# A change to a kernel

A Trainium2 kernel in raw Bass. Each change is traced through the code before it is run; then its result is given, and at the end why.

## The inputs

From the reference program:

~~~python
kernel_name = 'mk_adaln_d1_jaxref_r8_79fd5a'
_drawn_inputs = setup_inputs
def setup_inputs(seed: int=0):
    np.random.seed(seed)
    _w = jnp.asarray
    def _L0_attn_setup():
        import jax, jax.numpy as jnp
        import numpy as np
        B, S, E = (2, 256, 128)
        H, W_SIZE = (16, 128)
        D = E // H
        key = jax.random.key(seed)
        ks = jax.random.split(key, 7)
        std = 1.0 / np.sqrt(E)
        return {'x': jax.random.normal(ks[0], (B, S, E), dtype=jnp.float32), 'Wq': jax.random.normal(ks[1], (E, E), dtype=jnp.float32) * std, 'bq': jax.random.normal(ks[2], (E,), dtype=jnp.float32) * std, 'Wk': jax.random.normal(ks[3], (E, E), dtype=jnp.float32) * std, 'bk': jax.random.normal(ks[4], (E,), dtype=jnp.float32) * std, 'Wv': jax.random.normal(ks[5], (E, E), dtype=jnp.float32) * std, 'bv': jax.random.normal(ks[6], (E,), dtype=jnp.float32) * std}
    _L0_attn_in = _L0_attn_setup()
    def _L0_ffn_setup():
        import jax, jax.numpy as jnp
        import numpy as np
        D_MODEL = 128
        N_EXPERTS = 8
        TOP_K = 2
        FFN_HIDDEN = 4 * D_MODEL
        key = jax.random.key(seed)
        ks = jax.random.split(key, 6)
        def xavier(k, shape):
            fan_in, fan_out = (shape[-2], shape[-1])
            lim = jnp.sqrt(6.0 / (fan_in + fan_out))
            return jax.random.uniform(k, shape, jnp.float32, -lim, lim)
        x = jax.random.normal(ks[0], (4, 256, D_MODEL), jnp.float32)
        w_gate = xavier(ks[1], (N_EXPERTS, D_MODEL))
        W1 = xavier(ks[2], (N_EXPERTS, D_MODEL, FFN_HIDDEN))
        b1 = jnp.zeros((N_EXPERTS, FFN_HIDDEN), jnp.float32)
        W2 = xavier(ks[3], (N_EXPERTS, FFN_HIDDEN, D_MODEL))
        b2 = jnp.zeros((N_EXPERTS, D_MODEL), jnp.float32)
        return {'x': x, 'w_gate': w_gate, 'W1': W1, 'b1': b1, 'W2': W2, 'b2': b2}
    _L0_ffn_in = _L0_ffn_setup()
    _L0_c = _w((lambda *s: np.random.randn(*s).astype(np.float32) * 0.05)(32, 128))
    _L0_wmod = _w((lambda *s: np.random.randn(*s).astype(np.float32) * 0.05)(128, 6 * 128) * 128 ** (-0.5))
    _d = {'L0_attn_x': _L0_attn_in['x'], 'L0_attn_Wq': _L0_attn_in['Wq'], 'L0_attn_bq': _L0_attn_in['bq'], 'L0_attn_Wk': _L0_attn_in['Wk'], 'L0_attn_bk': _L0_attn_in['bk'], 'L0_attn_Wv': _L0_attn_in['Wv'], 'L0_attn_bv': _L0_attn_in['bv'], 'L0_ffn_w_gate': _L0_ffn_in['w_gate'], 'L0_ffn_W1': _L0_ffn_in['W1'], 'L0_ffn_b1': _L0_ffn_in['b1'], 'L0_ffn_W2': _L0_ffn_in['W2'], 'L0_ffn_b2': _L0_ffn_in['b2'], 'L0_c': _L0_c, 'L0_wmod': _L0_wmod}
    _x0 = _d['L0_attn_x']
    _d['L0_attn_x'] = jax.random.normal(jax.random.fold_in(jax.random.key(seed), 1), (32, 256, 128), dtype=_x0.dtype)
    del _x0
    return _d
def setup_inputs(seed=0):
    import zlib
    import numpy as np
    out = dict(_drawn_inputs(seed))
    spreads = {'L0_ffn_b1': (0.0, 0.764), 'L0_ffn_b2': (0.0, 0.611)}
    factors = {'L0_attn_bq': 8.0, 'L0_attn_bk': 8.0, 'L0_attn_bv': 8.0}
    for name, (base, spread) in spreads.items():
        noise = np.random.default_rng([zlib.crc32(name.encode()), seed]).standard_normal(out[name].shape)
        drawn = base * np.exp(spread * noise) if base else spread * noise
        out[name] = jnp.asarray(drawn.astype(out[name].dtype))
    for name, factor in factors.items():
        out[name] = (out[name] * factor).astype(out[name].dtype)
    return out
~~~

## The kernel

This version passes the check below. Parts that the changes do not touch are left out, as marked.

~~~python
from contextlib import ExitStack
import concourse.bass as bass
from concourse import mybir
P = 128
F32 = mybir.dt.float32
F32R = mybir.dt.float32r
BF16 = mybir.dt.bfloat16
I32 = mybir.dt.int32
ALU = mybir.AluOpType
ACT = mybir.ActivationFunctionType
AX_X = mybir.AxisListType.X
NB, S, E = 32, 256, 128
H, D = 16, 8
TOK = NB * S
WINDOW = 128
NBLK = S // WINDOW
HG = 4
GB = H // HG
CB = 2
CG = CB * GB
CT = CB * S
NT = CT // P
CHUNKS = NB // CB
GROUPS = CHUNKS * CG
R = S // H
C = S // R
CQ = C // 4
BODY = 2 * CG
BODIES = GROUPS // BODY
LAG = 16
SLOT = 32
SHIFT = 3 * D
NV = D + 1
EPS = 1e-5
MASKED = -1.0e30
U32 = mybir.dt.uint32
NE, TOPK = 8, 2
HID = 512
HC = HID // P
EXP = 2 * HID + HC + E
ROW = E + 2
TR = 256
REGION = TOK + TR
STEPS = -(-(TOPK * TOK + NE * (TR - 1)) // (4 * TR)) * 4
SU = 4
TAB_STEPS = 18
DVE_BIAS, DVE_SILU, DVE_WEIGHTS, DVE_MOD = 9, 21, 31, 51
def after(eng, sem, count):
    if not isinstance(count, int) or count > 0:
        eng.wait_ge(sem, count)
def live(i, n):
    return not isinstance(i, int) or 0 <= i < n
def over_groups(eng, slot):
    for g in range(BODY):
        slot(0, g)
    with eng.Fori(1, BODIES - 1) as it:
        for g in range(BODY):
            slot(it, g)
    for g in range(BODY):
        slot(BODIES - 1, g)
    for g in range(LAG):
        slot(BODIES, g)
NEWTON = 3
RSTD_STEPS = 3 + 3 * NEWTON
def rsqrt_guess(dve, sem, done, out, var, half):
    dve.tensor_scalar(half, var, EPS, None, ALU.add).then_inc(sem, 1)
    dve.wait_ge(sem, done + 1)
    dve.tensor_scalar(out.bitcast(I32), half.bitcast(I32), 1, None, ALU.logical_shift_right).then_inc(sem, 1)
    dve.wait_ge(sem, done + 2)
    dve.tensor_scalar(out.bitcast(I32), out.bitcast(I32), -1.0, float(0x5F3759DF - 2 ** 31), ALU.mult, ALU.add).then_inc(sem, 1)
def rsqrt_newton(dve, sem, done, k, out, half, tmp):
    done = done + 3 + 3 * k
    dve.wait_ge(sem, done)
    dve.tensor_tensor(tmp, out, out, ALU.mult).then_inc(sem, 1)
    dve.wait_ge(sem, done + 1)
    dve.scalar_tensor_tensor(out=tmp, in0=tmp, scalar=0.5, in1=half, op0=ALU.mult, op1=ALU.mult).then_inc(sem, 1)
    dve.wait_ge(sem, done + 2)
    dve.scalar_tensor_tensor(out=out, in0=tmp, scalar=-1.5, in1=out, op0=ALU.add, op1=ALU.mult).then_inc(sem, 1)
def over_steps(eng, step):
    bodies = STEPS // SU
    for u in range(SU):
        step(0, u)
    with eng.Fori(1, bodies - 1) as it:
        for u in range(SU):
            step(it, u)
    for u in range(SU):
        step(bodies - 1, u)
    step(bodies, 0)
def build(nc, x, wq, bq, wk, bk, wv, bv, w_gate, w1, b1, w2, b2, cond, wmod, out):
    with ExitStack() as ctx:
        def sb(name, shape, dt=F32):
            return ctx.enter_context(nc.sbuf_tensor(name, shape, dt))
        def passing(scope, name, shape, dt=F32):
            return scope.enter_context(nc.sbuf_tensor(name, shape, dt))
        def psum(name):
            return ctx.enter_context(nc.psum_tensor(name, [P, 512], F32))
        def sem(name):
            return ctx.enter_context(nc.semaphore(name))
        def dram(name, shape):
            return nc.dram_tensor(name, shape, F32, kind="Internal").ap()
# ... lines 101 to 109 left out
        pB = psum("pB")
        ident = sb("ident", [P, P])
# ... lines 112 to 144 left out
        nshift = sb("nshift", [P, 4, GB, HG, NBLK], F32R)
        nshiftT = sb("nshiftT", [HG * NBLK, 2, P], F32R)
# ... lines 147 to 260 left out
        s_nm = sem("s_nm")
        s_tm = sem("s_tm")
        s_tmcp = sem("s_tmcp")
        s_m = [sem("s_m0"), sem("s_m1")]
# ... lines 265 to 270 left out
        s_tocp = sem("s_tocp")
        s_mk = sem("s_mk")
        s_mkcp = sem("s_mkcp")
# ... lines 274 to 333 left out
        NLD = 8
        def hid_bank(r, c):
            bank = (pS1, pS2)[r][c // 2]
            return bank[:, (c % 2) * TR:(c % 2 + 1) * TR]
        def apart(eng, sem, count):
            if not isinstance(count, int):
                count = eng.to_reg(count)
                eng.wait_ge(s_ld, 16 * NLD)
            after(eng, sem, count)
# ... lines 343 to 346 left out
        def rows_of(ap, i, n=1):
            return ap[bass.ds(i, n)]
        @block.sync
        def _(sp):
# ... lines 351 to 358 left out
            def load_x_at(t, par):
                apart(sp, s_xn, NT * (t - 1))
                sp.dma_start(x_in[:, par, :, :].rearrange("p (b k) e -> p b k e", b=CB),
                             rows_of(x_tok, CB * t, CB).rearrange("b p k e -> p b k e")).then_inc(s_x[par], 16)
# ... lines 363 to 380 left out
            def store_v(u):
                apart(sp, s_v, u + 1)
                sp.dma_start(rows_of(v_rows, u).rearrange("o (a p) e -> p (o a) e", p=P),
                             v_tok[:, :, :]).then_inc(s_vst, 16)
            def load_v(u, par):
                apart(sp, s_pv, CG * (u - 1))
                apart(sp, s_mk, CB * (u - 1))
                apart(sp, s_vst, 16 * (u + 1))
                heads = rows_of(v_rows, u).rearrange("o t e -> (o t e)").rearrange(
                    "(h k p d) -> k p h d", k=NBLK, p=P, d=D)
                for k in range(NBLK):
                    sp.dma_start(v_slot[:, par, k, :, :, 0:D].rearrange("p g h d -> p (g h) d"),
                                 heads[k]).then_inc(s_vr, 16)
            def spread_q(u, par):
                apart(sp, s_q, CQ * (u + 1))
                apart(sp, s_s2, CG * HG * (u - 1))
                for h in range(HG):
                    rows = slice(SLOT * h, SLOT * h + SLOT)
                    sp.dma_start(q_diag[rows, par, :, h, :].bitcast(F32),
                                 q_pack[rows, :, :].bitcast(F32)).then_inc(s_qb, 16)
# ... lines 401 to 404 left out
            def slot(it, g):
                G, T, s = BODY * it + g, 2 * it + g // CG, g % CG
                par = (g // CG) % 2
                if s == 2 and live(T + 2, CHUNKS):
                    load_x_at(T + 2, par)
                if live(G - 1, GROUPS):
                    apart(sp, s_tmcp, G)
                    gp = (g - 1) % BODY
                    for h in range(HG):
                        row = SLOT * h + SHIFT
                        sp.dma_start(
                            q_diag[row:row + 1, gp // CG, gp % CG, h, :].bitcast(F32).rearrange("o (k i) -> o k i", k=NBLK),
                            nshiftT[NBLK * h:NBLK * h + NBLK, (g - 1) % 2, :].bitcast(F32)).then_inc(s_m[(g - 1) % 2], 16)
                if s == 1 and live(T + 1, CHUNKS) and live(T, CHUNKS):
                    store_v(T + 1)
                if s == 4 and live(T + 1, CHUNKS) and live(T, CHUNKS):
                    load_v(T + 1, 1 - par)
                if s == 5 and live(T + 1, CHUNKS) and live(T, CHUNKS):
                    spread_q(T + 1, 1 - par)
                if g % GB == 2 and live(GB * it + g // GB - 2, NB):
                    B = GB * it + g // GB - 2
                    apart(sp, s_h2, B)
                    sp.dma_start(cs_all[:, :, :], rows_of(mod_rows, B)[:, 3:5, :].broadcast_to([P, 2, E])).then_inc(s_cs, 16)
                if g % GB == 1:
                    B = GB * it + g // GB
# ... lines 430 to 439 left out
            def B_par(g):
                return (g // GB) % 2
# ... lines 442 to 447 left out
            def tile_load(it, u):
                st = SU * it + u
                if not live(st, STEPS):
                    return
                row = sp.value_load(table[0:1, 0, bass.ds(st, 1)], min_val=0, max_val=NE * REGION - TR)
                apart(sp, s_yout, NBLK * (st - SU + 1))
                sp.dma_start(xs[:, u, :, :],
                             x_expert[bass.ds(row, TR)].rearrange("(a p) w -> p a w", p=P)).then_inc(s_xs[u], 16)
            over_steps(sp, tile_load)
            sp.wait_ge(s_ysc, 16 * NBLK * STEPS)
            def last_load(t, r, n):
                apart(sp, s_fs[r], 16 * n)
                for k in range(TOPK):
                    sp.dma_start(fin_y[:, r, k, :, :],
                                 y_token[k * TOK:(k + 1) * TOK].rearrange("(t a p) e -> t p a e", a=NT, p=P)[
                                     bass.ds(t, 1)].rearrange("t p a e -> p (t a) e")).then_inc(s_fl[r], 16)
                sp.dma_start(fin_x[:, r, :, :].rearrange("p (b k) e -> p b k e", b=CB),
                             rows_of(x_mid_tok, CB * t, CB).rearrange("b p k e -> p b k e")).then_inc(s_fl[r], 16)
                sp.dma_start(fin_gb[:, r, :, :], rows_of(mod_rows, CB * t, CB)[:, 5, :].rearrange(
                    "(o b) e -> o b e", o=1).broadcast_to([P, CB, E])).then_inc(s_fl[r], 16)
            def last_store(t, r):
                apart(sp, s_fc, t + 1)
                sp.dma_start(rows_of(out_tok, CB * t, CB).rearrange("b p k e -> p b k e"),
                             fin_x[:, r, :, :].rearrange("p (b k) e -> p b k e", b=CB)).then_inc(s_fs[r], 16)
            last_load(0, 0, 0)
            with sp.Fori(0, CHUNKS // 2 - 1) as it:
                last_load(2 * it + 1, 1, it)
                last_store(2 * it, 0)
                last_load(2 * it + 2, 0, it + 1)
                last_store(2 * it + 1, 1)
            last_load(CHUNKS - 1, 1, CHUNKS // 2 - 1)
            last_store(CHUNKS - 2, 0)
            last_store(CHUNKS - 1, 1)
            for r in range(2):
                sp.wait_ge(s_fs[r], 16 * CHUNKS // 2)
        @block.gpsimd
        def _(pool):
            pool.memset(c_in[:, :], 0.0).then_inc(s_pool0, 1)
            pool.memset(bias_lhs[:, :, :, :], 0.0).then_inc(s_pool0, 1)
            pool.memset(q_diag[:, :, :, :, :].bitcast(F32).rearrange("p a g h i -> p (a g h i)"), 0.0).then_inc(s_pool0, 1)
            pool.memset(ident[:, :], 0.0).then_inc(s_pool0, 1)
            pool.memset(tri[:, :, :], 1.0).then_inc(s_pool0, 1)
            pool.memset(neg[:, :, :], 0.0).then_inc(s_pool0, 1)
            pool.memset(nfloor[:, :], 0.0).then_inc(s_pool0, 1)
            pool.memset(v_slot[:, :, :, :, :, :].rearrange("p a k g h d -> p (a k g h d)"), 0.0).then_inc(s_pool0, 1)
            pool.iota(row_id[:, :], pattern=[[0, 1]], base=0, channel_multiplier=1).then_inc(s_pool0, 1)
            pool.wait_ge(s_pool0, 9)
            pool.memset(v_slot[:, :, :, :, :, D:D + 1].rearrange("p a k g h d -> p (a k g h) d"), 1.0).then_inc(s_pool0, 1)
            pool.affine_select(out=ident[:, :], in_=ident[:, :], compare_op=ALU.not_equal, fill=1.0, base=0,
                               pattern=[[-1, P]], channel_multiplier=1).then_inc(s_pool0, 1)
            pool.affine_select(out=tri[:, 0, :], in_=tri[:, 0, :], compare_op=ALU.is_ge, fill=0.0, base=0,
                               pattern=[[-1, P]], channel_multiplier=1).then_inc(s_pool0, 1)
            pool.affine_select(out=tri[:, 1, :], in_=tri[:, 1, :], compare_op=ALU.is_ge, fill=0.0, base=-1,
                               pattern=[[1, P]], channel_multiplier=-1).then_inc(s_pool0, 1)
# ... lines 502 to 507 left out
            pool.wait_ge(s_pool0, 16)
            pool.tensor_copy(identb[:, :], ident[:, :]).then_inc(s_pool0, 1)
            pool.tensor_copy(before_b[:, :], tri[:, 1, :]).then_inc(s_pool0, 1)
            pool.memset(ones_b[:, :], 1.0).then_inc(s_pool0, 1)
# ... lines 512 to 525 left out
            def slot(it, g):
                G, T, s = BODY * it + g, 2 * it + g // CG, g % CG
                par = (g // CG) % 2
                if live(G - 2, GROUPS):
# ... lines 530 to 546 left out
                if g % GB == 3 and live(GB * it + g // GB - 1, NB):
                    B = GB * it + g // GB - 1
                    b = (g // GB - 1) % 2
                    apart(pool, s_mkcp, B + 1)
                    apart(pool, s_e, B + 1)
                    for k in range(NBLK):
# ... lines 553 to 555 left out
                    apart(pool, s_f1, NBLK * (B + 1))
                    apart(pool, s_tocp, GB * (B + 1))
                    rows = o_rows[:, b, :, :, :].rearrange("p k h v -> p (k h v)")
                    pool.tensor_tensor(rows, rows, o_tmp[:, :, :, :].rearrange("p k h v -> p (k h v)"),
                                       ALU.add).then_inc(s_f2, 1)
                if g % GB == 0 and live(GB * it + g // GB - 2, NB):
                    B = GB * it + g // GB - 2
# ... lines 563 to 596 left out
            def scatter_y(it, u):
                st = SU * it + u - 1
                if not live(st, STEPS):
                    return
                apart(pool, s_yout, NBLK * (st + 1))
                apart(pool, s_dest, st + 1)
                apart(pool, s_ysc, 16 * NBLK * st)
                for k in range(NBLK):
                    pool.indirect_dma_start(y_token[:, :], bass.IndirectOffsetOnAxis(ap=dest[:, (u - 1) % SU, k:k + 1], axis=0),
                                            y_out[:, (u - 1) % 2, k, :], None).then_inc(s_ysc, 16)
            over_steps(pool, scatter_y)
            def last_gate(t, r):
                apart(pool, s_fa, t + 1)
                y = fin_y[:, r, 0, :, :].rearrange("p (b k) e -> p b k e", b=CB)
                pool.tensor_tensor(y, y, fin_gb[:, r, :, :].unsqueeze(2).broadcast_to([P, CB, NBLK, E]),
                                   ALU.mult).then_inc(s_fb, 1)
            with pool.Fori(0, CHUNKS // 2) as it:
                last_gate(2 * it, 0)
                last_gate(2 * it + 1, 1)
        @block.vector
        def _(dve):
            dve0 = [0]
            def step(ins):
                dve0[0] += 1
                ins.then_inc(s_dve0, 1)
                dve.wait_ge(s_dve0, dve0[0])
# ... lines 623 to 657 left out
            for n in range(2):
                view = pP[0][:, n * P:(n + 1) * P].rearrange("p (c d) -> p c d", d=D)
                scale = float(D) ** -0.5 if n == 0 else 1.0
                step(dve.memset(w_slot[:, n, :, SHIFT:SLOT], 0.0))
                for part in range(3):
# ... lines 663 to 685 left out
            def layer_stats(t, par, n):
                dve.wait_ge(s_x[par], 16 * (n + 1))
                after(dve, s_aggr, NT * t)
                for a in range(NT):
                    dve.bn_stats(stats[:, a, :], x_in[:, par, a, :]).then_inc(s_stats, 1)
            def layer_mean(t):
                apart(dve, s_stats, NT * (t + 1))
                apart(dve, s_off, t)
                for a in range(NT):
                    dve.bn_aggr(mean_var[:, a, :], stats[:, a, :]).then_inc(s_aggr, 1)
            def layer_guess(t):
                dve.wait_ge(s_aggr, NT * (t + 1))
                after(dve, s_xn, NT * t)
                rsqrt_guess(dve, s_rstd, RSTD_STEPS * t, rstd[:, :], mean_var[:, :, 1], half_var[:, :])
            def layer_newton(t, k):
                rsqrt_newton(dve, s_rstd, RSTD_STEPS * t, k, rstd[:, :], half_var[:, :], r_tmp[:, :])
            def layer_offset(t):
                dve.wait_ge(s_rstd, RSTD_STEPS * (t + 1))
                dve.scalar_tensor_tensor(out=mean_off[:, :], in0=mean_var[:, :, 0], scalar=-1.0, in1=rstd[:, :],
                                         op0=ALU.mult, op1=ALU.mult).then_inc(s_off, 1)
            def layer_terms(t, par, n):
                layer_stats(t, par, n)
                layer_mean(t)
                layer_guess(t)
                for k in range(NEWTON):
                    layer_newton(t, k)
                layer_offset(t)
            def values(u):
                dve.wait_ge(s_pB, (CQ + 1) * u + 1)
                after(dve, s_vst, 16 * u)
                dve.tensor_tensor(v_tok[:, :, :], pP[1][:, :].rearrange("p (a e) -> p a e", a=NT),
                                  bv_all[:, :].unsqueeze(1).broadcast_to([P, NT, E]), ALU.add).then_inc(s_v, 1)
            def pack(u, n, i, par):
# ... lines 719 to 729 left out
                dve.scalar_tensor_tensor(out=dst, in0=rounded[:, n, :, :].bitcast(F32), scalar=low_mask[:, n:n + 1],
                                         in1=pP[n][:, :].rearrange("p (c n) -> p c n", c=4),
                                         op0=ALU.mult, op1=ALU.add).then_inc(s_q if n == 0 else s_k, 1)
            def batch_stats(B, b):
                dve.wait_ge(s_fin, B + 1)
                after(dve, s_aggr2, NBLK * B)
                for k in range(NBLK):
                    dve.bn_stats(stats2[:, k, :], x_new[:, b, k, :]).then_inc(s_stats2, 1)
            def batch_mean(B):
                apart(dve, s_stats2, NBLK * (B + 1))
                apart(dve, s_off2, B)
                for k in range(NBLK):
                    dve.bn_aggr(mean_var2[:, k, :], stats2[:, k, :]).then_inc(s_aggr2, 1)
            def batch_guess(B):
                dve.wait_ge(s_aggr2, NBLK * (B + 1))
                after(dve, s_n2, NBLK * B)
                rsqrt_guess(dve, s_rstd2, RSTD_STEPS * B, rstd2[:, :], mean_var2[:, :, 1], half_var2[:, :])
            def batch_newton(B, k):
                rsqrt_newton(dve, s_rstd2, RSTD_STEPS * B, k, rstd2[:, :], half_var2[:, :], r_tmp2[:, :])
            def batch_offset(B):
                dve.wait_ge(s_rstd2, RSTD_STEPS * (B + 1))
                dve.scalar_tensor_tensor(out=mean_off2[:, :], in0=mean_var2[:, :, 0], scalar=-1.0, in1=rstd2[:, :],
                                         op0=ALU.mult, op1=ALU.mult).then_inc(s_off2, 1)
            def take_logits(B):
                dve.wait_ge(s_lg, B + 1)
                dve.tensor_copy(logits[:, :, :].rearrange("p k x -> p (k x)"), pO[:, S:S + NBLK * NE]).then_inc(s_lgc, 1)
            def largest(B):
                apart(dve, s_lgc, B + 1)
                for k in range(NBLK):
                    dve.max(top[:, k, :], logits[:, k, :]).then_inc(s_mx, 1)
            def largest_at(B):
                apart(dve, s_mx, NBLK * (B + 1))
                for k in range(NBLK):
                    dve.max_index(top_at[:, k, :], top[:, k, :], logits[:, k, :]).then_inc(s_ix, 1)
                after(dve, s_eg, B)
                dve.tensor_tensor(top_arg[:, :, :], top[:, :, :], top[:, :, 0:1].broadcast_to([P, NBLK, NE]),
                                  ALU.subtract).then_inc(s_ein, 1)
                dve.wait_ge(s_ix, NBLK * (B + 1))
                dve.tensor_copy(top_atf[:, :, :], top_at[:, :, 0:TOPK]).then_inc(s_ixf, 1)
            def mark_chosen(B):
                dve.wait_ge(s_ixf, B + 1)
                for k in range(NBLK):
                    dve.tensor_tensor(chosen[:, k, :, :], expert_id[:, :].unsqueeze(1).broadcast_to([P, TOPK, NE]),
                                      top_atf[:, k, :].unsqueeze(2).broadcast_to([P, TOPK, NE]), ALU.is_equal).then_inc(s_oh, 1)
                dve.wait_ge(s_oh, NBLK * (B + 1))
                dve.tensor_tensor(chosen_b[:, :, :], chosen[:, :, 0, :], chosen[:, :, 1, :], ALU.add).then_inc(s_ch, 1)
            def places(B):
                dve.wait_ge(s_pre, B + 1)
                dve.tensor_tensor(place[:, :, :], pO[:, S:S + NBLK * NE].rearrange("p (k x) -> p k x", k=NBLK),
                                  next_row[:, :].unsqueeze(1).broadcast_to([P, NBLK, NE]), ALU.add).then_inc(s_pos, 1)
                dve.wait_ge(s_pos, 2 * B + 1)
                dve.tensor_tensor(next_row[:, :], pO[:, S + NBLK * NE:S + (NBLK + 1) * NE], next_row[:, :],
                                  ALU.add).then_inc(s_pos, 1)
            def chosen_places(B):
                for k in range(NBLK):
                    dve.tensor_tensor(place_of[:, k, :, :], chosen[:, k, :, :],
                                      place[:, k, :].unsqueeze(1).broadcast_to([P, TOPK, NE]), ALU.mult).then_inc(s_prod, 1)
            def rows_f(B):
                dve.wait_ge(s_prod, NBLK * (B + 1))
                dve.tensor_reduce(row_f[:, :, :].rearrange("p k e -> p (k e)"),
                                  place_of[:, :, :, :].rearrange("p k e x -> p (k e) x"), AX_X, ALU.add).then_inc(s_rowf, 1)
            def rows_i(B, b):
                dve.wait_ge(s_rowf, B + 1)
                dve.tensor_copy(row_i[:, b, :, :], row_f[:, :, :]).then_inc(s_row, 1)
            def gate_sums(B):
                dve.wait_ge(s_eg, B + 1)
                dve.tensor_reduce(gate_sum[:, :], top_exp[:, :, :], AX_X, ALU.add).then_inc(s_gsum, 1)
            def gate_inverse(B):
                dve.wait_ge(s_gsum, B + 1)
                dve.reciprocal(gate_inv[:, :], gate_sum[:, :]).then_inc(s_ginv, 1)
            def gates(B, b):
                dve.wait_ge(s_ginv, B + 1)
                dve.tensor_tensor(h2_rows[:, b, :, :, E + 1].rearrange("p e k -> p k e"), top_exp[:, :, 0:TOPK],
                                  gate_inv[:, :].unsqueeze(2).broadcast_to([P, NBLK, TOPK]), ALU.mult).then_inc(s_gate, 1)
# ... lines 804 to 810 left out
            def slot(it, g):
# ... lines 812 to 814 left out
                def maxima(h):
                    dve.wait_ge(s_s1, HG * G + h + 1)
                    dve.tensor_reduce(row_max[:, g % 2, h, :], pS1[h % 2][:, :].rearrange("p (k j) -> p k j", k=NBLK),
                                      AX_X, ALU.max).then_inc(s_red, 1)
# ... lines 819 to 830 left out
                if j == 3 and live(B - 2, NB):
                    batch_newton(B - 2, 1)
                if s == 5 and live(T + 2, CHUNKS):
                    layer_mean(T + 2)
                if s == 6 and live(T + 2, CHUNKS):
                    layer_offset(T + 2)
                if live(G, GROUPS):
# ... lines 838 to 840 left out
                if j == 0 and live(B - 1, NB):
                    dve.wait_ge(s_nm, GB * B)
                    after(dve, s_f1, NBLK * (B - 2))
                    dve.tensor_scalar(e_arg[:, (g // GB - 1) % 2, :],
                                      nshift[:, (g // GB - 1) % 4, :, :, :].bitcast(F32).rearrange("p g h k -> p (g h k)"),
                                      0.0, None, ALU.min).then_inc(s_earg, 1)
                if j == 2 and live(B - 3, NB):
                    largest_at(B - 3)
# ... lines 849 to 851 left out
                if j == 3 and live(B - 2, NB):
                    batch_newton(B - 2, 2)
                if s == 5 and live(T + 2, CHUNKS):
                    layer_guess(T + 2)
                if live(G, GROUPS):
# ... lines 857 to 866 left out
                if j == 1 and live(B - 2, NB):
                    batch_stats(B - 2, b)
                if s == 5 and live(T + 2, CHUNKS):
                    layer_newton(T + 2, 0)
                if j == 0 and live(B - 2, NB):
# ... lines 872 to 874 left out
                if live(G, GROUPS):
                    maxima(3)
                    dve.wait_ge(s_red, HG * G + HG)
                    dve.scalar_tensor_tensor(out=nshift[:, (g // GB) % 4, g % GB, :, :], in0=row_max[:, g % 2, :, :],
                                             scalar=-1.0, in1=nfloor[:, :].unsqueeze(1).broadcast_to([P, HG, NBLK]),
                                             op0=ALU.mult, op1=ALU.min).then_inc(s_nm, 1)
                if prep and 1 <= s <= CQ:
                    pack(T + 1, 0, s - 1, 1 - par)
# ... lines 883 to 886 left out
                if j == 2 and live(B - 2, NB):
                    batch_newton(B - 2, 0)
                if s == 4 and live(T + 2, CHUNKS):
                    layer_stats(T + 2, par, it + 1)
                if s == 5 and live(T + 2, CHUNKS):
                    layer_newton(T + 2, 1)
                    layer_newton(T + 2, 2)
# ... lines 894 to 900 left out
            def entry(ins):
                tab[0] += 1
                ins.then_inc(s_tab, 1)
                dve.wait_ge(s_tab, tab[0])
# ... lines 905 to 920 left out
            entry(dve.tensor_scalar(step_lim[:, :], step_lim[:, :], last_tile[:, 0:1], None, ALU.add))
            entry(dve.tensor_tensor(step_row[:, :], step_row[:, :], step_lim[:, :], ALU.min))
            entry(dve.tensor_scalar(step_row[:, :], step_row[:, :], float(TR), None, ALU.mult))
            entry(dve.scalar_tensor_tensor(out=step_row[:, :], in0=step_expert[:, :], scalar=float(REGION),
# ... lines 925 to 931 left out
            def weights(st, r):
                e = dve.value_load(table[0:1, 1, bass.ds(st, 1)], min_val=0, max_val=NE - 1)
                after(dve, s_y, st - SU + 1)
                after(dve, s_ysum, st - SU + 1)
                dve.tensor_copy(w_ring[:, r, :], experts[:, bass.ds(e, 1), :].rearrange("p o n -> p (o n)")).then_inc(s_w, 1)
            def turned(st, r, x):
                dve.wait_ge(s_xt, st + 1)
                dve.tensor_copy(xsT[:, r, :], pB[:, 0:TR]).then_inc(s_xtc, 1)
                after(dve, s_ysc, 16 * NBLK * (st - SU + 1))
                dve.tensor_copy(dest[:, x, :], xs[:, x, :, E]).then_inc(s_dest, 1)
            weights(0, 0)
            turned(0, 0, 0)
            def expert_step(it, u):
                st = SU * it + u
                if live(st + 1, STEPS):
                    weights(st + 1, (u + 1) % SU)
                    turned(st + 1, (u + 1) % 2, (u + 1) % SU)
                if live(st - 1, STEPS):
                    r = (u - 1) % 2
                    dve.wait_ge(s_y, st)
                    after(dve, s_yout, NBLK * (st - 2))
                    dve.tensor_tensor(y_sum[:, r, :, :], pO[:, 0:NBLK * E].rearrange("p (k e) -> p k e", k=NBLK),
                                      w_ring[:, (u - 1) % SU, 2 * HID + HC:EXP].unsqueeze(1).broadcast_to([P, NBLK, E]),
                                      ALU.add).then_inc(s_ysum, 1)
            over_steps(dve, expert_step)
            def last_sum(t, r, n):
                dve.wait_ge(s_fl[r], 64 * (n + 1))
                dve.tensor_tensor(fin_y[:, r, 0, :, :], fin_y[:, r, 0, :, :], fin_y[:, r, 1, :, :], ALU.add).then_inc(s_fa, 1)
            def last_add(t, r):
                dve.wait_ge(s_fb, t + 1)
                dve.tensor_tensor(fin_x[:, r, :, :], fin_x[:, r, :, :], fin_y[:, r, 0, :, :], ALU.add).then_inc(s_fc, 1)
            with dve.Fori(0, CHUNKS // 2) as it:
                for r in range(2):
                    last_sum(2 * it + r, r, it)
                    last_add(2 * it + r, r)
        @block.scalar
        def _(act):
            act.wait_ge(s_ld, 16 * NLD)
            act.activation(c_exp[:, :], c_in[:, :], ACT.Exp, scale=-1.0).then_inc(s_act0, 1)
            def modulate(u):
                act.wait_ge(s_pA, (CQ + 1) * u + 1)
                after(act, s_pB, (CQ + 1) * u)
                for b in range(CB):
                    act.activation(hT[:, b * S:(b + 1) * S], pP[0][:, b * S:(b + 1) * S], ACT.Identity,
                                   scale=scaleT[:, 0, bass.ds(CB * u + b, 1)],
                                   bias=shiftT[:, 0, bass.ds(CB * u + b, 1)]).then_inc(s_hT, 1)
            def round_piece(u, n, i):
                act.wait_ge(s_pB if n else s_pA, (CQ + 1) * u + 2 + i)
                act.activation(rounded[:, n, :, :].rearrange("p c n -> p (c n)"), pP[n][:, :],
                               ACT.Copy).then_inc(s_rk if n else s_rq, 1)
            def normalise(t, par):
                act.wait_ge(s_off, t + 1)
                after(act, s_pA, (CQ + 1) * (t - 1) + 1)
                for a in range(NT):
                    act.activation(xn[:, a, :], x_in[:, par, a, :], ACT.Identity, scale=rstd[:, a:a + 1],
                                   bias=mean_off[:, a:a + 1]).then_inc(s_xn, 1)
            normalise(0, 0)
            act.wait_ge(s_dve0, DVE_MOD)
            modulate(0)
            for i in range(CQ):
                round_piece(0, 0, i)
                round_piece(0, 1, i)
            normalise(1, 1)
            def slot(it, g):
                G, T, s = BODY * it + g, 2 * it + g // CG, g % CG
                par = (g // CG) % 2
                B, j = GB * it + g // GB, g % GB
                b = (g // GB) % 2
                prep = live(T + 1, CHUNKS) and live(T, CHUNKS)
                batch = GB * it + (g - 4) // GB
                b4 = ((g - 4) // GB) % 2
                def exponentials(h):
                    act.wait_ge(s_s2, HG * (G - 2) + h + 1)
                    if h == 0:
                        after(act, s_pv, G - 3)
                    act.activation(probs[:, g % 2, h, :], pS2[h % 2][:, :], ACT.Exp).then_inc(s_exp, 1)
                if live(G - 4, GROUPS):
                    act.wait_ge(s_to, G - 3)
                    if g % GB == 0:
                        after(act, s_fin, batch - 1)
                    act.copy(o_rows[:, b4, :, HG * (g % GB):HG * (g % GB) + HG, :],
                             pB[:, 0:NBLK * P].rearrange("p (k h m) -> p k h m", k=NBLK, h=HG)[:, :, :, 0:NV]).then_inc(s_tocp, 1)
                if j == 1 and live(B - 3, NB):
                    act.wait_ge(s_h2t, B - 2)
                    act.copy(h2T[:, :], pO[:, S:2 * S]).then_inc(s_h2c, 1)
                if live(G - 2, GROUPS):
                    exponentials(0)
                if prep and 2 <= s <= CQ + 1:
                    round_piece(T + 1, 1, s - 2)
                if live(G - 1, GROUPS):
                    act.wait_ge(s_tm, G)
                    after(act, s_m[(g - 1) % 2], 16 * HG * (BODY // 2 * it + (g - 1) // 2))
                    act.copy(nshiftT[:, (g - 1) % 2, :], pB[0:HG * NBLK, 0:P]).then_inc(s_tmcp, 1)
                if live(G - 2, GROUPS):
                    exponentials(1)
                if prep and s == 0:
                    modulate(T + 1)
                if prep and 1 <= s <= CQ:
                    round_piece(T + 1, 0, s - 1)
                if live(G - 2, GROUPS):
                    exponentials(2)
                if live(G - 4, GROUPS) and j == 3:
                    act.wait_ge(s_mk, batch + 1)
                    after(act, s_f1, NBLK * (batch - 1))
                    act.copy(o_mask[:, b4, :, :, :].rearrange("p k h v -> p (k h v)"),
                             pB[:, 0:NBLK * H * NV]).then_inc(s_mkcp, 1)
                if live(G - 3, GROUPS):
                    act.wait_ge(s_pv, G - 2)
                    after(act, s_to, G - 4)
                    act.copy(oT[:, (g - 3) % 2, :], pO[:, 0:S]).then_inc(s_ot, 1)
                if live(G - 2, GROUPS):
                    exponentials(3)
                if j == 0 and live(B - 3, NB):
                    act.wait_ge(s_off2, B - 2)
                    after(act, s_h2, B - 3)
                    for k in range(NBLK):
                        act.activation(h2f[:, k, :], x_new[:, (g // GB - 3) % 2, k, :], ACT.Identity, scale=rstd2[:, k:k + 1],
                                       bias=mean_off2[:, k:k + 1]).then_inc(s_n2, 1)
                if s == 6 and live(T + 2, CHUNKS):
                    normalise(T + 2, par)
                if j == 1 and live(B - 3, NB):
                    q = (g // GB - 3) % 2
                    act.copy(h2_rows[:, q, 1, :, 0:E], h2_rows[:, q, 0, :, 0:E]).then_inc(s_dup, 1)
                if j == 2 and live(B - 3, NB):
                    act.wait_ge(s_ein, B - 2)
# ... lines 1057 to 1080 left out
        def _(pe):
            pe.wait_ge(s_pool0, 17)
            pe.wait_ge(s_dve0, DVE_SILU)
            for n in range(3):
                pe.transpose(pP[0][:, n * P:(n + 1) * P], w_nat[:, n, :], ident[:, :])
            pe.transpose(pP[0][:, 3 * P:4 * P], c_in[:, :], ident[:, :]).then_inc(s_pe0, 1)
            pe.wait_ge(s_dve0, DVE_WEIGHTS)
            for half in range(2):
                pe.matmul(pP[half][0:NB, 0:3 * E], siluT[:, :], wmod_sb[:, 3 * half:3 * half + 3, :].rearrange("k m e -> k (m e)"),
                          start=True, stop=True)
            for half in range(2):
                for m in range(2):
                    last = pe.matmul(pB[:, (2 * half + m) * NB:(2 * half + m + 1) * NB], wmod_sb[:, 3 * half + m, :],
                                     siluT[:, :], start=True, stop=True)
            last.then_inc(s_pe0, 1)
            pe.wait_ge(s_dve0, DVE_MOD - 2)
            pe.wait_ge(s_ldx, 16 * (NE + 4))
            pe.transpose(pP[0][:, 0:NE * HC], b1_rows[:, :], ident[0:NE * HC, 0:NE * HC])
            pe.transpose(pP[0][:, NE * HC:NE * HC + NE], wg_rows[:, :], ident[0:NE, 0:NE]).then_inc(s_pe0, 1)
            pe.wait_ge(s_dve0, DVE_MOD)
            def tokens(u):
                pe.wait_ge(s_xn, NT * (u + 1))
                after(pe, s_q, CQ * u)
                for a in range(NT):
                    last = pe.transpose(pP[0][:, a * P:(a + 1) * P], xn[:, a, :], ident[:, :])
                last.then_inc(s_pA, 1)
            def values(u):
                pe.wait_ge(s_hT, CB * (u + 1))
                after(pe, s_k, CQ * u)
                for a in range(NT):
                    last = pe.matmul(pP[1][:, a * P:(a + 1) * P], hT[:, a * P:(a + 1) * P], wvT[:, :], start=True, stop=True)
                last.then_inc(s_pB, 1)
            def project(u, n, i):
                if n == 0:
                    pe.wait_ge(s_hT, CB * (u + 1))
                    after(pe, s_q, CQ * u + i)
                else:
                    pe.wait_ge(s_v, u + 1)
                    after(pe, s_k, CQ * u + i)
# ... lines 1120 to 1122 left out
                for c in range(4):
                    for h in range(HG):
                        last = pe.matmul(pP[n][SLOT * h:SLOT * h + SLOT, c * P:(c + 1) * P].rearrange("p (g r) -> p g r", r=R),
                                         w_slot[:, n, 4 * i + c, :], heads[:, h], start=False, stop=(c == 3),
                                         skip_group_check=True)
                last.then_inc(s_pB if n else s_pA, 1)
            tokens(0)
            values(0)
# ... lines 1131 to 1133 left out
            def slot(it, g):
                G, T, s = BODY * it + g, 2 * it + g // CG, g % CG
                B, j = GB * it + g // GB, g % GB
                par = (g // CG) % 2
                prep = live(T + 1, CHUNKS) and live(T, CHUNKS)
                def scores(h):
                    if s == 0 and h == 0:
                        pe.wait_ge(s_qb, 16 * HG * (T + 1))
                        pe.wait_ge(s_k, CQ * (T + 1))
                    after(pe, s_red, HG * G + h - 1)
                    for k in range(NBLK):
                        pe.matmul(pS1[h % 2][:, k * S:(k + 1) * S], q_diag[:, par, s, h, k * P:(k + 1) * P],
                                  k_pack[:, par, s, :], start=True, stop=False, skip_group_check=True)
                        o = k * S + (1 - k) * P
                        last = pe.matmul(pS1[h % 2][:, o:o + P], identb[:, :], neg[:, k, :], start=False, stop=True,
                                         skip_group_check=True)
                    last.then_inc(s_s1, 1)
                def shifted_scores(h):
                    g2 = (g - 2) % BODY
                    if h == 0:
                        pe.wait_ge(s_m[g % 2], 16 * HG * (BODY // 2 * it + (g - 2) // 2 + 1))
                    after(pe, s_exp, HG * (G - 2) + h - 1)
                    for k in range(NBLK):
                        last = pe.matmul(pS2[h % 2][:, k * S:(k + 1) * S], k_pack[:, g2 // CG, g2 % CG, k * P:(k + 1) * P],
                                         q_diag[:, g2 // CG, g2 % CG, h, :], start=True, stop=True)
                    last.then_inc(s_s2, 1)
                if live(G - 4, GROUPS):
                    pe.wait_ge(s_ot, G - 3)
                    if g % GB == 0:
                        after(pe, s_mkcp, B - 1)
                    else:
                        after(pe, s_tmcp, min(G - 1, GROUPS) if isinstance(G, int) else G - 1)
                    for k in range(NBLK):
                        last = pe.transpose(pB[:, k * P:(k + 1) * P], oT[:, (g - 4) % 2, k * P:(k + 1) * P], ident[:, :])
                    last.then_inc(s_to, 1)
                after(pe, s_ot, min(G - 3, GROUPS) if isinstance(G, int) else G - 3)
                if j == 1 and live(B - 3, NB):
                    pe.wait_ge(s_h2, B - 2)
                    for k in range(NBLK):
                        last = pe.transpose(pO[:, S + k * P:S + (k + 1) * P], h2_rows[:, (g // GB - 3) % 2, 0, k, 0:E],
                                            ident[:, :])
                    last.then_inc(s_h2t, 1)
                if j == 2 and live(B - 3, NB):
                    pe.wait_ge(s_h2c, B - 2)
                    for k in range(NBLK):
                        last = pe.matmul(pO[:, S + k * NE:S + (k + 1) * NE], h2T[:, k * P:(k + 1) * P], wgT[:, :],
                                         start=True, stop=True)
                    last.then_inc(s_lg, 1)
                if j == 3 and live(B - 3, NB):
                    pe.wait_ge(s_ch, B - 2)
                    first, second = chosen_b[:, 0, :], chosen_b[:, 1, :]
                    pre = [pO[:, S + n * NE:S + (n + 1) * NE] for n in range(NBLK + 1)]
                    pe.matmul(pre[0], before_b[:, :], first, start=True, stop=True)
                    pe.matmul(pre[1], before_b[:, :], second, start=True, stop=False)
                    pe.matmul(pre[1], ones_b[:, :], first, start=False, stop=True)
                    pe.matmul(pre[2], ones_b[:, :], first, start=True, stop=False)
                    pe.matmul(pre[2], ones_b[:, :], second, start=False, stop=True).then_inc(s_pre, 1)
                if live(G, GROUPS):
                    scores(0)
                if live(G - 2, GROUPS):
                    shifted_scores(0)
                if live(G - 1, GROUPS):
                    pe.wait_ge(s_nm, G)
                    after(pe, s_tocp, G - 3)
                    pe.transpose(pB[0:HG * NBLK, 0:P],
                                 nshift[:, ((g - 1) // GB) % 4, (g - 1) % GB, :, :].bitcast(F32).rearrange("p h k -> p (h k)"),
                                 ident[:, :]).then_inc(s_tm, 1)
                if live(G, GROUPS):
                    scores(1)
                if live(G - 2, GROUPS):
                    shifted_scores(1)
                if prep and s == 0:
                    tokens(T + 1)
                if prep and 1 <= s <= CQ:
                    project(T + 1, 0, s - 1)
                if live(G, GROUPS):
                    scores(2)
                if live(G - 2, GROUPS):
                    shifted_scores(2)
                if j == 3 and live(B - 1, NB):
                    g4 = (g - 7) % BODY
                    after(pe, s_tmcp, min(G, GROUPS) if isinstance(G, int) else G)
                    pe.wait_ge(s_tocp, G - 3)
                    for k in range(NBLK):
                        heads = v_slot[:, g4 // CG, 1 - k, g4 % CG:g4 % CG + GB, :, 0:NV].rearrange("p g h v -> p (g h) v")
                        last = pe.matmul(pB[:, k * H * NV:(k + 1) * H * NV].rearrange("p (h v) -> p h v", v=NV),
                                         tri[:, k, :], heads, start=True, stop=True)
                    last.then_inc(s_mk, 1)
# ... lines 1222 to 1228 left out
                if live(G - 3, GROUPS):
                    g3 = (g - 3) % BODY
                    pe.wait_ge(s_aff, 2 * (G - 2))
                    after(pe, s_ot, G - 3)
# ... lines 1233 to 1239 left out
                if live(G, GROUPS):
                    scores(3)
                if live(G - 2, GROUPS):
                    shifted_scores(3)
                if prep and s == 0:
                    values(T + 1)
# ... lines 1246 to 1248 left out
            def turn(st, r, n):
                pe.wait_ge(s_xs[r], 16 * (n + 1))
                after(pe, s_xtc, st)
                for k in range(NBLK):
                    last = pe.transpose(pB[:, k * P:(k + 1) * P], xs[:, r, k, 0:E], ident[:, :])
                last.then_inc(s_xt, 1)
            turn(0, 0, 0)
# ... lines 1256 to 1258 left out
                def hidden(c):
                    if c == 0:
                        pe.wait_ge(s_w, st + 1)
                        pe.wait_ge(s_xtc, st + 1)
                        after(pe, s_gelu, HC * (st - 1))
                    pe.matmul(hid_bank(r, c), w_ring[:, u, c * P:(c + 1) * P], xsT[:, r, :],
                              start=True, stop=True).then_inc(s_hid, 1)
# ... lines 1266 to 1284 left out
_INS = ["L0_attn_x", "L0_attn_Wq", "L0_attn_bq", "L0_attn_Wk", "L0_attn_bk", "L0_attn_Wv", "L0_attn_bv",
        "L0_ffn_w_gate", "L0_ffn_W1", "L0_ffn_b1", "L0_ffn_W2", "L0_ffn_b2", "L0_c", "L0_wmod"]
_OUTS = [((NB, S, E), "float32")]
def kernel(**inputs):
# ... lines 1289 to 1294 left out
    for name in _INS:
        a = _np.ascontiguousarray(inputs[name])
        arrays[f"in_{name}_dram"] = a
        args.append(nc.dram_tensor(f"in_{name}_dram", a.shape, _mybir.dt.from_np(a.dtype), kind="ExternalInput").ap())
    for i, (shape, dtype) in enumerate(_OUTS):
        dt = _mybir.dt.from_np(_np.dtype(dtype))
        args.append(nc.dram_tensor(f"out_{i}_dram", shape, dt, kind="ExternalOutput").ap())
# ... lines 1302 to 1305 left out
~~~

## The check

Each version is built for the chip and then run in the instruction-level simulator with its race detector on. The run must end, and the outputs must be finite and agree with the reference within bounds. A version can fail by a data race, a semaphore race, a deadlock, NaN or inf, wrong values, a read of memory that it has not written, or a refusal by the build. The simulator fills memory that was never written with NaN and refuses most reads of bytes that still belong to an earlier tile.

## Change 1, to the kernel above

~~~diff
--- before.py
+++ after.py
@@ -1005,6 +1005,12 @@
                     if h == 0:
                         after(act, s_pv, G - 3)
                     act.activation(probs[:, g % 2, h, :], pS2[h % 2][:, :], ACT.Exp).then_inc(s_exp, 1)
+                if live(G - 1, GROUPS):
+                    act.wait_ge(s_tm, G)
+                    after(act, s_m[(g - 1) % 2], 16 * HG * (BODY // 2 * it + (g - 1) // 2))
+                    act.copy(nshiftT[:, (g - 1) % 2, :], pB[0:HG * NBLK, 0:P]).then_inc(s_tmcp, 1)
+                if live(G - 2, GROUPS):
+                    exponentials(0)
                 if live(G - 4, GROUPS):
                     act.wait_ge(s_to, G - 3)
                     if g % GB == 0:
@@ -1014,14 +1020,8 @@
                 if j == 1 and live(B - 3, NB):
                     act.wait_ge(s_h2t, B - 2)
                     act.copy(h2T[:, :], pO[:, S:2 * S]).then_inc(s_h2c, 1)
-                if live(G - 2, GROUPS):
-                    exponentials(0)
                 if prep and 2 <= s <= CQ + 1:
                     round_piece(T + 1, 1, s - 2)
-                if live(G - 1, GROUPS):
-                    act.wait_ge(s_tm, G)
-                    after(act, s_m[(g - 1) % 2], 16 * HG * (BODY // 2 * it + (g - 1) // 2))
-                    act.copy(nshiftT[:, (g - 1) % 2, :], pB[0:HG * NBLK, 0:P]).then_inc(s_tmcp, 1)
                 if live(G - 2, GROUPS):
                     exponentials(1)
                 if prep and s == 0:
@@ -1157,12 +1157,21 @@
                         last = pe.matmul(pS2[h % 2][:, k * S:(k + 1) * S], k_pack[:, g2 // CG, g2 % CG, k * P:(k + 1) * P],
                                          q_diag[:, g2 // CG, g2 % CG, h, :], start=True, stop=True)
                     last.then_inc(s_s2, 1)
+                if live(G, GROUPS):
+                    scores(0)
+                if live(G - 1, GROUPS):
+                    pe.wait_ge(s_nm, G)
+                    after(pe, s_tocp, G - 4)
+                    if j == 0:
+                        after(pe, s_mkcp, B - 1)
+                    pe.transpose(pB[0:HG * NBLK, 0:P],
+                                 nshift[:, ((g - 1) // GB) % 4, (g - 1) % GB, :, :].bitcast(F32).rearrange("p h k -> p (h k)"),
+                                 ident[:, :]).then_inc(s_tm, 1)
+                if live(G - 2, GROUPS):
+                    shifted_scores(0)
                 if live(G - 4, GROUPS):
                     pe.wait_ge(s_ot, G - 3)
-                    if g % GB == 0:
-                        after(pe, s_mkcp, B - 1)
-                    else:
-                        after(pe, s_tmcp, min(G - 1, GROUPS) if isinstance(G, int) else G - 1)
+                    after(pe, s_tmcp, min(G, GROUPS) if isinstance(G, int) else G)
                     for k in range(NBLK):
                         last = pe.transpose(pB[:, k * P:(k + 1) * P], oT[:, (g - 4) % 2, k * P:(k + 1) * P], ident[:, :])
                     last.then_inc(s_to, 1)
@@ -1188,16 +1197,6 @@
                     pe.matmul(pre[1], ones_b[:, :], first, start=False, stop=True)
                     pe.matmul(pre[2], ones_b[:, :], first, start=True, stop=False)
                     pe.matmul(pre[2], ones_b[:, :], second, start=False, stop=True).then_inc(s_pre, 1)
-                if live(G, GROUPS):
-                    scores(0)
-                if live(G - 2, GROUPS):
-                    shifted_scores(0)
-                if live(G - 1, GROUPS):
-                    pe.wait_ge(s_nm, G)
-                    after(pe, s_tocp, G - 3)
-                    pe.transpose(pB[0:HG * NBLK, 0:P],
-                                 nshift[:, ((g - 1) // GB) % 4, (g - 1) % GB, :, :].bitcast(F32).rearrange("p h k -> p (h k)"),
-                                 ident[:, :]).then_inc(s_tm, 1)
                 if live(G, GROUPS):
                     scores(1)
                 if live(G - 2, GROUPS):
~~~

### Trace

1. Diff, in order.
- ACT `slot`: the `s_tm` copy (pB[0:8, 0:128] to `nshiftT`, `s_tmcp`) and `exponentials(0)` move to the slot's front, ahead of the `s_to` and h2T copies.
- PE `slot`: `scores(0)`, the nshift transpose (called tm here) and `shifted_scores(0)` move ahead of the oT transposes. tm now waits `s_tocp` G-4, plus `s_mkcp` B-1 when j == 0.
- oT transposes: one wait, `s_tmcp` min(G, GROUPS).
- The old PE block after `s_pre` goes.

2. Does tm still follow the previous read of oT's pB columns? In slot G, ACT's o_rows copy brings `s_tocp` to G-3, so slot G-1 leaves G-4. At G=8 the last copy before tm is number 4, and the wait is 4. `after(pe, s_tocp, G - 4)` closes it.

3. Mask product in pB: is it read before tm in the next slot? It is written at j == 3, and its copy brings `s_mkcp` to B. At G=8 (B=2), copy number 1 was made in slot 7, and the wait is B-1 = 1. At G=256 (B=32) the wait is 31, made in slot 255. At j 1 to 3 an earlier tm has already passed this wait. Closed.

4. oT transposes over tm's output: `s_tmcp` min(G, 256) means this slot's nshiftT copy is done. In the tail, G=257 to 259 wait for 256, which is reached in slot 256. The old j == 0 wait on `s_mkcp` is now taken by tm, which is live in every j == 0 slot with G-4 live. The mask product still waits `s_tmcp` G and `s_tocp` G-3, both made earlier in ACT's slot. Closed.

5. Can the new order hang?
- tm(G) needs `s_nm` G, from DVE slot G-1, whose scores PE issued in that slot, and ACT's copies of slot G-1.
- ACT's nshiftT copy needs only tm and earlier `s_m` transfers.
- `exponentials(0)` needs `shifted_scores(0)`, now ahead of the oT transposes, and `s_pv` G-3 from PE slot G-1.
- The oT transposes need `s_ot` G-3, from ACT slot G-1.
No printed wait closes a cycle. Some DVE lines before nshift are left out and are not guessed at.

6. Which waits went along with tm's old place? Before, `shifted_scores(0)` stood before tm and waited `s_m[g % 2]`; those DMAs start only after `apart(sp, s_tmcp, G)` in the SP slot of the preceding group. That proved slot G-1's nshiftT copy finished before tm(G) overwrote pB[0:8, 0:128]. Now tm is issued before that wait. Does anything else order tm(G) after the copy of slot G-1?

7. G=8. In slot 7 the oT transposes waited `s_tmcp` 7. Ordered.

8. G=3 and G=4 have no earlier oT transpose in slots 2 and 3. In slot 2, `shifted_scores(2)` waits `s_exp` 4·0+1 = 1, produced by ACT's `exponentials(0)`, issued after the slot-2 nshiftT copy. ACT is strict FIFO in the Trainium skill's engine queue account, and slot 3's `shifted_scores(2)` gives the same for G=4. These have a path.

9. G=2. Slot 1 on PE: G-2 = -1, so no shifted scores; G-4 is dead, so no `s_tmcp` wait. tm(1) writes pB and raises `s_tm` to 1. ACT slot 1 waits `s_tm` 1, reads pB[0:8, 0:128] and raises `s_tmcp` to 1.
Slot 2 on PE, before tm(2): `scores(0)` waits `s_red` 7; tm waits `s_nm` 2; `s_tocp` -2 is skipped; j=2 takes no `s_mkcp`.

10. Could those waits carry the ACT read indirectly? `s_red` 7 and `s_nm` 2 come from DVE slot 1, from `s_s1` counts of PE's own scores. DVE's `pack(1, 0, 0)`, which consumes ACT's slot-1 rounding, is issued after the `s_nm` increment. PE's printed `project(1, 0, 0)` in slot 1 waits `s_hT` 4 (ACT slot 0) and `s_q` 4 (the prologue's packs). `values(1)` waits on slot-0 work too. `exponentials` is dead in ACT slot 1. No printed edge leads from the `s_tmcp` = 1 copy to tm(2). Left-out lines of `slot` and `project` are not assumed to add one.

11. Consequence: tm(2) writes the same eight partitions and columns of pB that ACT may still read. In time ACT is probably early, but timing is no order. The Trainium skill's PSUM page demands a semaphore guard per bank and quadrant between a TensorE write and a ScalarE read.

12. Other accesses: `q_diag`, `nshift` (four deep), `probs` and pO keep their waits, and `nshiftT` keeps its `s_m` guard. `exponentials(0)` ahead of the o_rows copy touches pS2 and `probs` only. No new operand form appears.

13. Forecast: steady state is ordered and no hang shows. The one fault is at the start, slot 2's nshift transpose against slot 1's nshiftT copy of pB, once ordered through `s_m`. The race detector should report it, with values likely unharmed. The remaining doubt is an edge in left-out lines.

Verdict before the run: it fails with a data race (chance of passing: 13 in 100).

### Result

The version failed with a data race.

~~~text
PsumBankConflict: PSUM bank conflict (core 0): PE WRITE(pB) and the earlier Activation READ(pB) both use PSUM bank 7, partitions 0-31, and nothing orders them: the earlier instruction is Activation instruction #22 and engine PE is only synchronized with Activation instructions through #21.
Prior Instruction I-5192 : ACT TensorCopy wait:S[s_tm]>=1 out=[dt.float32r@nshiftT_set:[[256, 8], [1, 128]]] in=[dt.float32@pB_set:[[512, 8], [1, 128]]]  update:S[s_tmcp]++1
Current Instruction I-7108 :  PE Matmult wait:S[s_nm]>=2 out=[dt.float32@pB_set:[[512, 8], [1, 128]]] in=[dt.float32@ident_set:[[128, 128], [1, 128]], dt.float32@nshift_set+8:[[128, 128], [1, 8]]] start_tensor_calc=True stop_tensor_calc=True is_transpose=True tile_size=(128, 32) tile_position=(0, 0)  update:S[s_tm]++1
~~~

## Trying a fix

Steps 9 to 11 found this. The message's PE Matmult I-7108, waiting `s_nm` 2, is tm(2); Activation instruction #22, I-5192, is slot 1's nshiftT copy, and PE is synchronized only through #21. The repair must supply `s_tmcp` G-1 before tm in every slot.

~~~diff
--- before.py
+++ after.py
@@ -1162,4 +1162,5 @@
                 if live(G - 1, GROUPS):
                     pe.wait_ge(s_nm, G)
+                    after(pe, s_tmcp, G - 1)
                     after(pe, s_tocp, G - 4)
                     if j == 0:
~~~

At G=2 the wait is 1, raised by the very copy that the message names; at G=256 it is 255. The copy of slot G-1 depends on tm(G-1) and older `s_m` transfers, never on tm(G), so no cycle forms. At G=1 the count is 0 and the wait is skipped. The remaining risk is a second conflict that the first one hid, through left-out lines or another wait that lost cover; the other pB counts recount correctly. Chance of passing: 88 in 100.

The patched version passed the check.

The run confirms that the `s_tmcp` G-1 wait removes the conflict; the patched version was not run on a chip. It cures the fault. The cause's "in every slot" is too wide: the order is missing at G=2 alone, and elsewhere the wait repeats order already there. The forecast's "at G=256 it is 255" is false: GROUPS is 128, so the last is G=128 with 127. The hoist stays; no other place needs mending.

## Why change 1 failed

The deciding rule is in the Trainium skill's PSUM page: TensorE writes and ScalarE reads of one bank and quadrant need a semaphore guard, and overlap raises `PSUM_COLLISION`. Before the change, `shifted_scores(0)` stood ahead of the transpose and its `s_m` wait supplied that guard from G=2 on. A chip could be harmed if ACT lags; likely timing keeps them apart (not run).

The trace in hindsight. Steps 6 and 9 decided it: the lost `s_m` wait and the slot-1 copy against the slot-2 transpose, exactly the message's pair. False numbers stand in steps 3 and 4. Step 3: "At G=256 (B=32)" and "made in slot 255"; GROUPS is 16 · 8 = 128, so it is G=128 and slot 127. Step 4: "min(G, 256)", "G=257 to 259 wait for 256" and "reached in slot 256"; the tail is G=129 to 131, waits for 128, reached in slot 128. Its closure for the tail also left the o_rows copy unaddressed; `s_ot` G-3, issued on ACT after that copy in slot G-1, covers it, and the patched version needed no wait there. Step 10 left doubt about left-out lines; the message settles that no edge there orders the pair.

To carry over. When a PSUM write is hoisted above another call in a software pipeline, list the waits inside that call and retest the first slots, where the steady-state waits are skipped because their groups are not live or their counts are not positive.
